# A change to a kernel

A Trainium2 kernel in raw Bass. Each change is traced through the code before it is run; then its result is given, and at the end why.

## The inputs

From the reference program:

~~~python
kernel_name = 'mk_seq_preln_d2_jaxref_r8_7530a3'
~~~

The reference program's inputs, by name, type and shape:

~~~text
L0_attn_h: float32 [4, 1024, 128]
L0_attn_Wqvk: float32 [128, 384]
L0_attn_Wo: float32 [128, 128]
L0_ffn_router_w: float32 [128, 8]
L0_ffn_gate_proj: float32 [8, 128, 352]
L0_ffn_up_proj: float32 [8, 128, 352]
L0_ffn_down_proj: float32 [8, 352, 128]
L1_attn_w_q: float32 [128, 128]
L1_attn_w_k: float32 [128, 32]
L1_attn_w_v: float32 [128, 32]
L1_attn_w_o: float32 [128, 128]
L1_attn_g: float32 [128]
L1_ffn_W1: float32 [128, 512]
L1_ffn_b1: float32 [512]
L1_ffn_quantum_phases: float32 [512]
L1_ffn_quantum_weights_real: float32 [512]
L1_ffn_quantum_weights_imag: float32 [512]
L1_ffn_W2: float32 [512, 128]
L1_ffn_b2: float32 [128]
~~~

## The kernel

This version passes the check below. Parts that the changes do not touch are left out, as marked.

~~~python
from contextlib import ExitStack
import numpy as np
import concourse.bass as bass
from concourse import mybir
F32 = mybir.dt.float32
BF16 = mybir.dt.bfloat16
ALU = mybir.AluOpType
ACT = mybir.ActivationFunctionType
AX = mybir.AxisListType.X
P = 128
B, S, D = 4, 1024, 128
H, HD, KV = 16, 8, 4
T = B * S // P
GT = 4
NG = T // GT
GW = GT * P
E, F0 = 8, 352
FCH = [(0, 128), (128, 128), (256, 96)]
F1 = 512
FC = F1 // P
LN_EPS = 1e-5
RMS_EPS = float(np.finfo(np.float32).eps)
SCALE = 1.0 / float(np.sqrt(D))
MASKED = -1e30
NQ = B * 4
SPL = 3
CROSS = SPL * SPL * HD
KROWS = CROSS + SPL
SLOTS = 4
PR = 8
HALF = 512
TWO_PI = 2.0 * np.pi
C1 = 6.28125
C2 = float(TWO_PI - C1)
ROUND = 12582912.0
PI_IN = 3.1415925
AT_ONE = 1
class Chain:
    def __init__(self, eng, sem, own_wait=False):
        self.eng, self.sem, self.start, self.n, self.own_wait = eng, sem, 0, 0, own_wait
    def done(self, ins):
        self.n += 1
        ins.then_inc(self.sem, 1)
        self.eng.wait_ge(self.sem, self.start + self.n)
        if self.own_wait:
            self.eng.nop(nofuse=True)
    def loop(self, turn, each):
        self.first = self.start + self.n
        self.start, self.n = self.first + turn * each, 0
    def end_loop(self, turns, each):
        assert self.n == each, (self.n, each)
        self.start, self.n = self.first + turns * each, 0
class Heads:
    def __init__(self, causal, letters):
        self.causal = causal
        self.groups = [(h, t) for h in range(2) for t in range(8) if not causal or t // 4 <= h]
        self.G = len(self.groups)
        self.last_of_half = [max(m for m, (h, _) in enumerate(self.groups) if h == half) for half in range(2)]
        self.events = self.order(letters)
    def cols(self, m):
        h, t = self.groups[m]
        return max(0, P * t - HALF * h) if self.causal else 0
    def diagonal(self, m):
        h, t = self.groups[m]
        return self.causal and t // 4 == h
    def keys(self, i):
        return P * (i + 1) if self.causal else S
# ... lines 68 to 88 left out
ORDERS = [
# ... lines 90 to 92 left out
LAYERS = [Heads(True, ORDERS[0]), Heads(False, ORDERS[1])]
QUAD_LOADS = 2 * SPL * SPL + 1
def build(nc, h_in, Wqvk, Wo0, router_w, gate_proj, up_proj, down_proj, w_q, w_k, w_v, w_o, g_rms,
          W1, b1, phases, w_real, w_imag, W2, b2, rope, out):
    q_parts = [nc.dram_tensor(f"q_parts{l}", (SPL, P, B * S), BF16, kind="Internal").ap() for l in range(2)]
    k_parts = [nc.dram_tensor(f"k_parts{l}", (SPL, r, B * S), BF16, kind="Internal").ap()
# ... lines 99 to 101 left out
    with ExitStack() as ctx:
        def sb(name, shape, dt=F32):
            return ctx.enter_context(nc.sbuf_tensor(name, shape, dt))
        def sem(name):
            return ctx.enter_context(nc.semaphore(name))
# ... lines 107 to 109 left out
        Q = sb("Q", [P, SLOTS, 4, S], BF16)
        K = sb("K", [P, SLOTS, 4, S], BF16)
        V = sb("V", [P, SLOTS, 8, 4 * (HD + 1)])
# ... lines 113 to 149 left out
        BT = T // B
# ... lines 151 to 171 left out
        ew = sb("ew", [P, T, E])
        lower = sb("lower", [P, E, E])
        ra = sb("ra", [P, GT, E])
        rb = sb("rb", [P, GT, E])
        rc = sb("rc", [P, GT, E])
        r1 = sb("r1", [P, GT])
        r2 = sb("r2", [P, GT])
        cmp1 = sb("cmp1", [P, GT, E, E])
        cmp2 = sb("cmp2", [P, GT, E, E])
        tc1 = sb("tc1", [P, FC])
# ... lines 182 to 186 left out
        coef = sb("coef", [P, FC])
        argb = sb("argb", [P, FC])
        y = sb("y", [P, GT, D])
        ps = ctx.enter_context(nc.psum_tensor("ps", [P, 8, 512], F32))
        def score_a(n):
            return ps[:, 2 * n:2 * n + 2, :].rearrange("p b n -> p (b n)")
        PV_BANK, MISC = 6, 7
        x_in = [sem(f"x_in{b}") for b in range(B)]
        wqvk_in, w_in = sem("wqvk_in"), sem("w_in")
        consts = sem("consts")
        vec, pool_own = sem("vector_own"), sem("gpsimd_own")
        names = ("normed", "turned", "h_ready", "stats", "stats_ready", "rstd_ready", "q_out", "k_out", "v_out",
                 "qk_sb", "v_taken", "hi_done", "rest_done", "mid_done", "split_done", "scores", "max_done", "negmax_ready", "negmaxT_psum",
                 "negmaxT_ready", "negmax_rows", "scoresT", "exp_done", "pv_done", "o_copied", "o_turned",
                 "attn_done")
        from_one = ("rstd_ready", "qk_sb", "v_taken", "rest_done", "split_done", "o_copied", "o_turned",
                    "attn_done")
        s = [{n: sem(f"{n}{l}") for n in names} for l in range(2)]
        for l in range(2):
            s[l]["parts_written"] = [sem(f"parts_written{l}_{half}") for half in range(2)]
        loaded = [[sem(f"loaded{l}_{k}") for k in range(SLOTS)] for l in range(2)]
        pre = {n: sem("pre_" + n) for n in
               ("attn_staged", "a_turned", "a_ready", "wo_out", "stats", "rstd", "normed", "turned", "h_ready",
                "logits", "shifted", "exped", "weights")}
        moe = {n: sem("moe_" + n) for n in ("gate", "up", "silu", "mul", "down", "acc")}
        ff = {n: sem("ff_" + n) for n in
              ("attn_staged", "a_turned", "a_ready", "wo_out", "added", "stats", "rstd", "normed", "turned", "h_ready",
               "hidden", "arg", "hid", "turns", "reduced", "sine", "mixed", "relu", "y_out", "y_ready", "stored")}
        theta = {n: sem("theta_" + n) for n in ("reduced", "sines", "coef")}
        weights = [
            (wo0[:, :], Wo0), (wr[:, :], router_w),
            (wg[:, :, :], gate_proj.rearrange("e d f -> d e f")), (wu[:, :, :], up_proj.rearrange("e d f -> d e f")),
            *[(wd[0:w, c, :, :], down_proj[:, f:f + w, :].rearrange("e f d -> f e d")) for c, (f, w) in enumerate(FCH)],
            (wq1[:, :], w_q), (wk1[:, :], w_k), (wv1[:, :], w_v), (wo1[:, :], w_o), (gcol[:, :], g_rms),
            (w1[:, :], W1), (w2[:, :, :], W2.rearrange("(c p) d -> p c d", p=P)), (b1c[:, :], b1),
            (th[:, :], phases), (wrl[:, :], w_real), (wim[:, :], w_imag),
            (b2r[:, :], b2.rearrange("(a d) -> a d", a=1).broadcast_to([P, D])), (ropeT[:, :], rope),
        ]
        starting = [s[l][n] for l in range(2) for n in from_one] + [moe["down"]] + \
            [ff[n] for n in ("arg", "y_ready", "a_turned", "stored")]
        block = ctx.enter_context(nc.Block())
        def apart(eng):
            eng.nop(nofuse=True)
        @block.sync
        def _(sp):
            for b in range(B):
                tiles = slice(b * BT, (b + 1) * BT)
                sp.dma_start(x[:, tiles, :], x_dram[:, tiles, :]).then_inc(x_in[b], 16)
            for semaphore in starting:
                sp.sem_inc(semaphore, 1)
            sp.sem_inc(ff["y_out"], FC)
            for l in range(2):
                sl = s[l]
                def load(b, q):
                    for a in range(SPL):
                        heads = q_parts[l][a, :, bass.ts(b, S)].rearrange("(h i) n -> i h n", i=HD)
                        heads = heads[:, 4 * q:4 * q + 4, :] if l == 0 else heads[:, q:H:KV, :]
                        for r in range(SPL):
                            row = (a * SPL + r) * HD
                            sp.dma_start(Q[row:row + HD, q, :, :], heads).then_inc(loaded[l][q], 16)
                            keys = k_parts[l][r, :, bass.ts(b, S)].rearrange("(h i) n -> i h n", i=HD)
                            keys = keys[:, 4 * q:4 * q + 4, :] if l == 0 else keys[:, q:q + 1, :]
                            sp.dma_start(K[row:row + HD, q, 0:keys.shape[1], :], keys).then_inc(loaded[l][q], 16)
                    w = (HD + 1) * (4 if l == 0 else 1)
                    sp.dma_start(V[:, q, :, 0:w], v1[:, bass.ts(b, 8), w * q:w * q + w]).then_inc(loaded[l][q], 16)
                def negmax_rows(q, g):
                    sp.wait_ge(sl["negmaxT_ready"], g + 1)
                    for c in range(SPL):
                        sp.dma_start(Q[CROSS + c:CROSS + c + 1, q, :, :].rearrange("c j (i n) -> c (j i) n", n=P),
                                     negmaxT[32 * c:32 * c + 32, :]).then_inc(sl["negmax_rows"], 16)
                sp.wait_ge(consts, 6)
                sp.wait_ge(sl["v_taken"], 2 + AT_ONE)
                for half in range(2):
                    sp.wait_ge(sl["parts_written"][half], 32)
                for q in range(2):
                    load(0, q)
                sp.wait_ge(sl["v_taken"], NG + AT_ONE)
                for half in range(2):
                    sp.wait_ge(sl["parts_written"][half], 32 * (NG // 2))
                load(0, 2)
                negmax_rows(0, 0)
                def batch(b, final):
                    for q in range(4):
                        g = 4 * b + q
                        if q == 0 or not final:
                            sp.wait_ge(sl["o_turned"], 2 * g + AT_ONE)
                            load(b if q == 0 else b + 1, (q + 3) % 4)
                        if q < 3 or not final:
                            negmax_rows((q + 1) % 4, g + 1)
                with sp.Fori(0, B - 1) as b:
                    batch(b, False)
                batch(B - 1, True)
            with sp.Fori(0, NG) as u:
                sp.wait_ge(ff["y_ready"], u + 1 + AT_ONE)
                sp.dma_start(out_dram[:, bass.ts(u, GT), :], y[:, :, :]).then_inc(ff["stored"], 16)
            sp.wait_ge(ff["stored"], 16 * NG + AT_ONE)
        @block.gpsimd
        def _(pool):
# ... lines 285 to 291 left out
            for m in (ident, identb):
                pool.affine_select(out=m[:, :], in_=m[:, :], compare_op=ALU.not_equal, fill=1.0, base=0,
                                   pattern=[[-1, P]], channel_multiplier=1).then_inc(consts, 1)
            pool.affine_select(out=causal[:, :], in_=causal[:, :], compare_op=ALU.is_ge, fill=MASKED, base=0,
                               pattern=[[-1, P]], channel_multiplier=1).then_inc(consts, 1)
            pool.affine_select(out=lower[:, :, :], in_=lower[:, :, :], compare_op=ALU.is_ge, fill=1.0, base=0,
                               pattern=[[-1, E], [1, E]], channel_multiplier=0).then_inc(consts, 1)
            pool.memset(v1[:, :, HD::HD + 1], 1.0).then_inc(consts, 1)
            pool.wait_ge(consts, 5)
            apart(pool)
            def inverse(ready, done, u):
                pool.wait_ge(ready, u + 1)
                apart(pool)
                own.done(pool.tensor_scalar(rtmp[:, :], mv[:, :, 1], LN_EPS, 1.0, ALU.add, ALU.mult))
                pool.tensor_tensor(rstd[:, :], rtmp[:, :], power[:, :], ALU.pow).then_inc(done, 1)
            def inverse_of_batches():
                for b in range(B):
                    pool.wait_ge(s[0]["stats_ready"], b + 1)
                    apart(pool)
                    tiles = slice(b * BT, (b + 1) * BT)
                    own.done(pool.tensor_scalar(rtmp_b[:, tiles], mv_all[:, tiles, 1], LN_EPS, 1.0, ALU.add, ALU.mult))
                    own.done(pool.tensor_tensor(rstd_all[:, tiles], rtmp_b[:, tiles], power_b[:, :], ALU.pow))
                    pool.sem_inc(s[0]["rstd_ready"], 1)
            def inverse_rms(u):
                pool.wait_ge(s[1]["stats_ready"], u + 1)
                apart(pool)
                var = mv1[:, :, 1]
                own.done(pool.tensor_scalar(rtmp1[:, :], var, LN_EPS, 1.0, ALU.add, ALU.mult))
                own.done(pool.tensor_tensor(rms[:, :], rtmp1[:, :], power[:, :], ALU.pow))
                own.done(pool.tensor_tensor(rtmp1[:, :], var, rms[:, :], ALU.mult))
                own.done(pool.tensor_tensor(rtmp1[:, :], rtmp1[:, :], rms[:, :], ALU.mult))
                own.done(pool.tensor_scalar(rtmp1[:, :], rtmp1[:, :], RMS_EPS, 1.0, ALU.add, ALU.mult))
                own.done(pool.tensor_tensor(rtmp1[:, :], rtmp1[:, :], power[:, :], ALU.pow))
                own.done(pool.tensor_tensor(rstd_all[:, bass.ts(u, GT)], rms[:, :], rtmp1[:, :], ALU.mult))
                pool.sem_inc(s[1]["rstd_ready"], 1)
            def write_parts(l):
                sl = s[l]
                rows_k = P if l == 0 else KV * HD
                with pool.Fori(0, NG // 2) as v:
                    for half in range(2):
                        u = 2 * v + half
                        pool.wait_ge(sl["split_done"], 2 * u + 2 + AT_ONE)
                        pool.dma_start(q_parts[l][:, :, bass.ts(u, GW)].rearrange("c p n -> p c n"),
                                       parts[:, half, 0, :, :]).then_inc(sl["parts_written"][half], 16)
                        pool.dma_start(k_parts[l][:, :, bass.ts(u, GW)].rearrange("c p n -> p c n"),
                                       parts[0:rows_k, half, 1, :, :]).then_inc(sl["parts_written"][half], 16)
            own.done(pool.memset(K[64:96, 0:2, :, :], 1.0))
            inverse_of_batches()
            pool.memset(K[64:96, 2:4, :, :], 1.0).then_inc(consts, 1)
            pool.wait_ge(consts, 6)
            apart(pool)
            write_parts(0)
            inverse(pre["stats"], pre["rstd"], 0)
            with pool.Fori(0, NG - 1) as u:
                own.loop(u, 8)
                inverse(pre["stats"], pre["rstd"], u + 1)
                inverse_rms(u)
            own.end_loop(NG - 1, 8)
            inverse_rms(NG - 1)
            write_parts(1)
            def turn_counts(u, c):
                pool.wait_ge(ff["arg"], FC * u + c + 1 + AT_ONE)
                apart(pool)
                own.done(pool.tensor_scalar(turns[:, c, :], arg[:, c, :], 1.0, ROUND, ALU.mult, ALU.add))
                pool.tensor_scalar(turns[:, c, :], turns[:, c, :], -ROUND, 1.0,
                                   ALU.add, ALU.mult).then_inc(ff["turns"], 1)
            def add_b2(u):
                pool.wait_ge(ff["stored"], 16 * u + AT_ONE)
                pool.tensor_tensor(y[:, :, :], x[:, bass.ts(u, GT), :],
                                   b2r[:, :].unsqueeze(1).broadcast_to([P, GT, D]), ALU.add)\
                    .then_inc(ff["added"], 1)
# ... lines 363 to 381 left out
        def _(pe):
            def turn(src, bank, done):
                for k in range(GT):
                    last = pe.transpose(ps[:, bank, k * P:(k + 1) * P], src[:, k, :], ident[:, :])
                last.then_inc(done, 1)
# ... lines 387 to 394 left out
                def turned(u, half):
                    pe.wait_ge(sl["normed"], u + 1)
                    turn(tokens, 4 * half, sl["turned"])
# ... lines 398 to 419 left out
            def attention(l):
# ... lines 421 to 423 left out
                def pass_a(quad, slot, j, i):
                    n = 32 * quad + 8 * j + i
                    buf = score_a(i % 2)
                    kj = j if l == 0 else 0
                    if not isinstance(n, int) or n >= 2:
                        pe.wait_ge(sl["max_done"], n - 1)
                    w = hd.keys(i)
                    for c in range(0, w, 512):
                        e = min(c + 512, w)
                        diag = hd.causal and e == w
                        last = pe.matmul(buf[:, c:e], Q[0:CROSS, slot, j, i * P:(i + 1) * P],
                                         K[0:CROSS, slot, kj, c:e], start=True, stop=not diag)
                        if diag:
                            last = pe.matmul(buf[:, w - P:w], identb[:, :], causal[:, :],
                                             start=False, stop=True)
                    last.then_inc(sl["scores"], 1)
# ... lines 440 to 452 left out
                def pv(g, q, m):
# ... lines 454 to 465 left out
                    last.then_inc(sl["pv_done"], 1)
                def negmax_turn(g, g_prev_norms):
                    pe.wait_ge(sl["negmax_ready"], g + 1)
                    pe.wait_ge(sl["attn_done"], g_prev_norms + AT_ONE)
                    pe.transpose(ps[0:SPL * 32, MISC, 0:P // 2].bitcast(BF16),
                                 negmax[:, :, :].rearrange("p c n -> p (c n)"), identb[:, :])\
                        .then_inc(sl["negmaxT_psum"], 1)
                def out_turn(g, h, turned_max):
                    pe.wait_ge(sl["o_copied"], 2 * g + h + 1 + AT_ONE)
                    pe.wait_ge(sl["attn_done"], 2 * g + h + AT_ONE)
                    pe.wait_ge(sl["negmaxT_ready"], turned_max)
                    for k in range(4):
                        last = pe.transpose(ps[:, MISC, k * P:(k + 1) * P], oT[:, k * P:(k + 1) * P], ident[:, :])
                    last.then_inc(sl["o_turned"], 1)
                def quad_loaded(b, q):
                    pe.wait_ge(loaded[l][q], 16 * QUAD_LOADS * (b + 1))
                quad_loaded(0, 0)
                for n in range(32):
                    pass_a(0, 0, n // 8, n % 8)
                quad_loaded(0, 1)
                for n in range(8):
                    pass_a(1, 1, 0, n)
                negmax_turn(0, 0)
                def batch(b, final):
                    for q in range(4):
                        g = 4 * b + q
                        more_1, more_2 = not (final and q == 3), not (final and q >= 2)
                        pe.wait_ge(sl["negmax_rows"], 16 * SPL * (g + 1))
                        for ev in hd.events:
                            if ev[0] == "B":
                                pass_b(g, q, ev[1], ev[2])
                            elif ev[0] == "A":
                                k = ev[1]
                                if k < 24 and more_1:
                                    pass_a(g + 1, (q + 1) % 4, 1 + k // 8, k % 8)
                                if k >= 24 and more_2:
                                    if k == 24:
                                        quad_loaded(b + (q >= 2), (q + 2) % 4)
                                    pass_a(g + 2, (q + 2) % 4, 0, k % 8)
                            elif ev[0] == "PV":
                                pv(g, q, ev[1])
                            elif ev[0] == "MT" and more_1:
                                negmax_turn(g + 1, 2 * g + ev[1])
                            elif ev[0] == "OT":
                                out_turn(g, ev[1], g + 1 + (ev[2] if more_1 else 0))
# ... lines 511 to 513 left out
            def prepare(u, stage):
                if stage == 0:
                    pe.wait_ge(pre["attn_staged"], u + 1)
                    pe.wait_ge(pre["h_ready"], u)
                    turn(tokens, 6, pre["a_turned"])
                elif stage == 1:
                    pe.wait_ge(pre["a_ready"], u + 1)
                    pe.wait_ge(pre["weights"], u)
                    for k in range(GT):
                        last = pe.matmul(ps[:, 7, k * D:(k + 1) * D], aT[:, k * P:(k + 1) * P], wo0[:, :],
                                         start=True, stop=True)
                    last.then_inc(pre["wo_out"], 1)
                elif stage == 2:
                    pe.wait_ge(pre["normed"], u + 1)
                    turn(tokens2, 6, pre["turned"])
                else:
                    pe.wait_ge(pre["h_ready"], u + 1)
                    for k in range(GT):
                        last = pe.matmul(ps[:, 7, k * E:(k + 1) * E], hT[:, k * P:(k + 1) * P], wr[:, :],
                                         start=True, stop=True)
                    last.then_inc(pre["logits"], 1)
            def gate_up(u, e):
                for c, (f, w) in enumerate(FCH):
# ... lines 537 to 555 left out
            def experts(u, more):
                for e in range(E):
                    gate_up(u, e)
                    if e:
                        down(u, e - 1)
                    if more and e in (1, 2, 5, 6):
                        prepare(u + 1, (1, 2, 5, 6).index(e))
                down(u, E - 1)
# ... lines 564 to 578 left out
            def ff_hidden(u, c):
                if c == 0:
                    pe.wait_ge(ff["h_ready"], u + 1)
                if not isinstance(u, int) or u > 0:
                    pe.wait_ge(ff["hid"], FC * u + c + 1 - FC)
                pe.matmul(ps[:, 2 + c, :], w1[:, c * P:(c + 1) * P], hT_all[:, bass.ts(u, GW)],
                          start=True, stop=True).then_inc(ff["hidden"], 1)
# ... lines 586 to 593 left out
            def feed_forward(u, before=True, now=True, following=True, more=True):
# ... lines 595 to 612 left out
                if now:
                    ff_out(u, 0)
            pe.wait_ge(consts, 5)
            pe.wait_ge(wqvk_in, 16)
            project(0)
            attention(0)
            pe.wait_ge(w_in, 16 * len(weights))
            for stage in range(4):
                prepare(0, stage)
# ... lines 622 to 637 left out
        def _(act):
# ... lines 639 to 658 left out
                def body(v, half, more):
                    u = 2 * v + half
                    if not isinstance(v, int) or v > 0:
                        act.wait_ge(sl["parts_written"][half], 32 * v)
                    for n in range(2):
                        r = rows[n]
                        if l == 0:
                            act.wait_ge(sl[("q_out", "k_out")[n]], u + 1)
                            src = ps[0:r, 4 * half + 1 + n, :]
                        else:
                            act.wait_ge(sl["qk_sb"], 2 * u + n + 1 + AT_ONE)
                            src = qk32[0:r, n, :]
                        act.activation(parts[0:r, half, n, 0, :], src, ACT.Copy).then_inc(sl["hi_done"], 1)
                    if more:
                        input_of(u + 2, half)
                    act.wait_ge(sl["v_out"], u + 1)
                    act.activation(v1[:, bass.ts(u, GT), 0:nh * (HD + 1)]
                                   .rearrange("p t (h i) -> p t h i", i=HD + 1)[:, :, :, 0:HD],
                                   ps[:, 4 * half + 3, 0:GT * nh * HD].rearrange("p (t h i) -> p t h i", t=GT, i=HD),
                                   ACT.Copy).then_inc(sl["v_taken"], 1)
                    for n in range(2):
                        r = rows[n]
                        act.wait_ge(sl["rest_done"], 2 * u + n + 1 + AT_ONE)
                        act.activation(parts[0:r, half, n, 1, :], rest[0:r, n, :], ACT.Copy)\
                            .then_inc(sl["mid_done"], 1)
# ... lines 684 to 695 left out
                def negmax_copy(g):
                    act.wait_ge(sl["negmaxT_psum"], g + 1)
                    if not isinstance(g, int) or g > 0:
                        act.wait_ge(sl["negmax_rows"], 16 * SPL * g)
                    act.activation(negmaxT[:, :], ps[0:SPL * 32, MISC, 0:P // 2].bitcast(BF16),
                                   ACT.Copy).then_inc(sl["negmaxT_ready"], 1)
                negmax_copy(0)
                def batch(b, final):
                    for q in range(4):
                        g = 4 * b + q
                        for ev in hd.events:
                            if ev[0] == "B":
                                m, j = ev[1], ev[2]
                                n = nB * g + 4 * m + j
                                c = hd.cols(m)
                                act.wait_ge(sl["scoresT"], n + 1)
                                if j == 0:
                                    act.wait_ge(sl["pv_done"], G * g + m + 1)
                                act.activation(probs[:, (4 * m + j) % PR, c:HALF], ps[:, 4 + j % 2, c:HALF],
                                               ACT.Exp, scale=SCALE).then_inc(sl["exp_done"], 1)
                            elif ev[0] == "OC":
                                act.wait_ge(sl["pv_done"], G * g + hd.last_of_half[ev[1]] + 3)
                                act.activation(oT[:, :], ps[:, PV_BANK, :], ACT.Copy)\
                                    .then_inc(sl["o_copied"], 1)
                            elif ev[0] == "MC" and not (final and q == 3):
                                negmax_copy(g + 1)
# ... lines 722 to 724 left out
            def prepare(u, stage):
                if stage == 0:
                    act.wait_ge(pre["a_turned"], u + 1)
                    act.activation(aT[:, :], ps[:, 6, :], ACT.Copy).then_inc(pre["a_ready"], 1)
                elif stage == 2:
                    act.wait_ge(pre["turned"], u + 1)
                    act.wait_ge(pre["logits"], u)
                    act.activation(hT[:, :], ps[:, 6, :], ACT.Copy)
                    act.activation(hT_all[:, bass.ts(u, GW)], ps[:, 6, :], ACT.Copy).then_inc(pre["h_ready"], 1)
                elif stage == 3:
                    act.wait_ge(pre["shifted"], u + 1)
                    act.activation(rb[:, :, :], ra[:, :, :], ACT.Exp).then_inc(pre["exped"], 1)
            def experts(u, more):
                for e in range(E):
                    for c, (f, w) in enumerate(FCH):
                        n = 3 * (E * u + e) + c
                        par = (3 * e + c) % 2
                        act.wait_ge(moe["gate"], n + 1)
                        act.wait_ge(moe["mul"], n + 1)
                        act.activation(gated[0:w, par, :], ps[0:w, par, :], ACT.Silu).then_inc(moe["silu"], 1)
                    if more and e in (1, 5, 7):
                        prepare(u + 1, e // 2)
            act.wait_ge(consts, 5)
            project(0)
            act.wait_ge(theta["reduced"], 1)
# ... lines 750 to 759 left out
            def ff_prepare(u, stage):
                if stage == 0:
                    act.wait_ge(ff["a_turned"], u + 1 + AT_ONE)
                    act.activation(aT[:, :], ps[:, 0, :], ACT.Copy).then_inc(ff["a_ready"], 1)
                else:
                    act.wait_ge(ff["turned"], u + 1)
                    act.activation(hT_all[:, bass.ts(u, GW)], ps[:, 7, :], ACT.Copy).then_inc(ff["h_ready"], 1)
            def hidden(u, c):
                act.wait_ge(ff["hidden"], FC * u + c + 1)
# ... lines 769 to 774 left out
            def sines(u, c):
                act.wait_ge(ff["reduced"], FC * u + c + 1)
                act.activation(arg[:, c, :], arg[:, c, :], ACT.Sin, scale=2.0 * PI_IN).then_inc(ff["sine"], 1)
            def relu(u, c):
                act.wait_ge(ff["mixed"], FC * u + c + 1)
                act.wait_ge(ff["y_out"], FC * u + c + 1)
                act.activation(act1[:, c, :], arg[:, c, :], ACT.Relu).then_inc(ff["relu"], 1)
# ... lines 782 to 801 left out
            with act.Fori(0, NG - 3) as v:
                feed_forward(v + 1)
            feed_forward(NG - 2, more=False)
            feed_forward(NG - 1, following=False, more=False)
            feed_forward(NG, now=False, following=False, more=False)
        @block.vector
        def _(dve):
            own = Chain(dve, vec)
            dve.sem_inc(moe["mul"], 2)
            dve.sem_inc(moe["acc"], 2)
            for l in range(2):
                dve.sem_inc(s[l]["pv_done"], 2)
            def reduce_angle(dst, src):
                own.done(dve.tensor_scalar(tc1[:, :], src, 1.0 / TWO_PI, ROUND, ALU.mult, ALU.add))
                own.done(dve.tensor_scalar(tc1[:, :], tc1[:, :], ROUND, None, ALU.subtract))
                own.done(dve.scalar_tensor_tensor(tc2[:, :], tc1[:, :], -C1, src, ALU.mult, ALU.add))
                own.done(dve.scalar_tensor_tensor(tc2[:, :], tc1[:, :], -C2, tc2[:, :], ALU.mult, ALU.add))
                own.done(dve.tensor_scalar(dst, tc2[:, :], PI_IN, -PI_IN, ALU.min, ALU.max))
            def phases_terms():
                dve.wait_ge(w_in, 16 * len(weights))
                reduce_angle(thr[:, :], th[:, :])
                own.done(dve.tensor_scalar(thc[:, :], thr[:, :], float(np.pi / 2), None, ALU.add))
                own.done(dve.scalar_tensor_tensor(argb[:, :], b1c[:, :], 0.1, thr[:, :], ALU.mult, ALU.add))
                own.done(dve.tensor_scalar(argb[:, :], argb[:, :], 1.0 / TWO_PI, None, ALU.mult))
                reduce_angle(thc[:, :], thc[:, :])
                dve.tensor_copy(thc[:, :], thc[:, :]).then_inc(theta["reduced"], 1)
                dve.wait_ge(theta["sines"], 2)
                own.done(dve.tensor_tensor(cos_th[:, :], cos_th[:, :], wrl[:, :], ALU.mult))
                own.done(dve.tensor_tensor(sin_th[:, :], sin_th[:, :], wim[:, :], ALU.mult))
                own.done(dve.tensor_tensor(cos_th[:, :], cos_th[:, :], sin_th[:, :], ALU.add))
                own.done(dve.scalar_tensor_tensor(coef[:, :], cos_th[:, :], 0.1, wim[:, :], ALU.mult, ALU.mult))
            def statistics(u, ready):
# ... lines 834 to 840 left out
                last.then_inc(ready, 1)
            def normalise(u, rstd_ready, dst, done):
                dve.wait_ge(rstd_ready, u + 1)
                for k in range(GT):
                    last = dve.tensor_scalar(dst[:, k, :], x[:, u * GT + k, :], mv[:, k, 0:1], rstd[:, k:k + 1],
                                             ALU.subtract, ALU.mult)
                last.then_inc(done, 1)
            def project(l):
                sl = s[l]
                rows = (P, P if l == 0 else KV * HD)
                def statistics_of_batch(b):
                    dve.wait_ge(x_in[b], 16)
                    apart(dve)
                    for k in range(BT):
                        last = dve.bn_stats(stats_b[:, k, :], x[:, b * BT + k, :])
                    own.done(last)
                    apart(dve)
                    for k in range(BT):
                        last = dve.bn_aggr(mv_all[:, b * BT + k, :], stats_b[:, k, :])
                    own.done(last)
                    dve.sem_inc(sl["stats_ready"], 1)
                def norm(u):
                    if l == 1:
                        dve.wait_ge(sl["rstd_ready"], u + 1 + AT_ONE)
                    elif isinstance(u, int) and u < 2:
                        dve.wait_ge(sl["rstd_ready"], 1 + AT_ONE)
                    if not isinstance(u, int) or u > 0:
                        dve.wait_ge(sl["turned"], u)
                    for k in range(GT):
                        last = dve.tensor_scalar(tokens[:, k, :], x[:, u * GT + k, :], mv_all[:, u * GT + k, 0:1],
                                                 rstd_all[:, bass.ds(u * GT + k, 1)], ALU.subtract, ALU.mult)
                    last.then_inc(sl["normed"], 1)
                def body(u, half, more):
                    src = [ps[0:rows[n], 4 * half + 1 + n, :] for n in range(2)]
                    if l == 1:
                        for n, out_sem in enumerate(("q_out", "k_out")):
                            dve.wait_ge(sl[out_sem], u + 1)
                            dve.wait_ge(sl["rest_done"], 2 * u + AT_ONE)
                            dve.tensor_tensor(qk32[0:rows[n], n, :], src[n], ropeT[0:rows[n], half * GW:(half + 1) * GW],
                                              ALU.mult).then_inc(sl["qk_sb"], 1)
                            src[n] = qk32[0:rows[n], n, :]
                        if more:
                            norm(u + 2)
                    dve.wait_ge(sl["split_done"], 2 * u + AT_ONE)
                    for n in range(2):
                        dve.wait_ge(sl["hi_done"], 2 * u + n + 1)
                        dve.tensor_tensor(rest[0:rows[n], n, :], src[n], parts[0:rows[n], half, n, 0, :], ALU.subtract)\
                            .then_inc(sl["rest_done"], 1)
                    if l == 0 and more:
                        norm(u + 2)
                    for n in range(2):
                        dve.wait_ge(sl["mid_done"], 2 * u + n + 1)
                        dve.tensor_tensor(parts[0:rows[n], half, n, 2, :], rest[0:rows[n], n, :],
                                          parts[0:rows[n], half, n, 1, :], ALU.subtract).then_inc(sl["split_done"], 1)
                if l == 0:
                    statistics_of_batch(0)
                norm(0)
                norm(1)
                if l == 0:
                    for b in range(1, B):
                        statistics_of_batch(b)
                    dve.wait_ge(sl["rstd_ready"], B + AT_ONE)
                with dve.Fori(0, NG // 2 - 1) as v:
                    for half in range(2):
                        body(2 * v + half, half, True)
                for half in range(2):
                    body(NG - 2 + half, half, False)
            def attention(l):
                sl, hd = s[l], LAYERS[l]
                def row_max(quad, j, i, par):
                    n = 32 * quad + 8 * j + i
                    dve.wait_ge(sl["scores"], n + 1)
                    dve.tensor_reduce(rowmax[:, par, 8 * j + i:8 * j + i + 1], score_a(i % 2)[:, 0:hd.keys(i)],
                                      AX, ALU.max).then_inc(sl["max_done"], 1)
                def negmax_split(g, par):
                    dve.wait_ge(sl["max_done"], 32 * g + 32)
                    if not isinstance(g, int) or g > 0:
                        dve.wait_ge(sl["negmaxT_psum"], g)
                    mx = rowmax[:, par, :]
                    own.done(dve.tensor_scalar(negmax[:, 0, :], mx, -1.0, None, ALU.mult))
                    own.done(dve.scalar_tensor_tensor(negrest[:, :], mx, -1.0, negmax[:, 0, :],
                                                      ALU.mult, ALU.subtract))
                    own.done(dve.tensor_copy(negmax[:, 1, :], negrest[:, :]))
                    dve.tensor_tensor(negmax[:, 2, :], negrest[:, :], negmax[:, 1, :], ALU.subtract)\
                        .then_inc(sl["negmax_ready"], 1)
                def normalise_out(g, b, q, h):
                    dve.wait_ge(sl["o_turned"], 2 * g + h + 1 + AT_ONE)
                    o = ps[:, MISC, :].rearrange("p (k j c) -> p k j c", k=4, c=32)
                    own.done(dve.reciprocal(rden[:, :, :], o[:, :, :, HD]))
                    dst = attn[:, bass.ds(8 * b + 4 * h, 4), :]
                    dst = dst.rearrange("p k (a c i) -> p k a c i", a=4, c=4)
                    dst = dst[:, :, q, :, :] if l == 0 else dst[:, :, :, q, :]
                    dve.tensor_tensor(dst, o[:, :, :, 0:HD], rden[:, :, :].unsqueeze(3).broadcast_to([P, 4, 4, HD]),
                                      ALU.mult).then_inc(sl["attn_done"], 1)
                for n in range(32):
                    row_max(0, n // 8, n % 8, 0)
                for n in range(8):
                    row_max(1, 0, n, 1)
                negmax_split(0, 0)
                def batch(b, final):
                    for q in range(4):
                        g = 4 * b + q
                        more_1, more_2 = not (final and q == 3), not (final and q >= 2)
                        for ev in hd.events:
                            if ev[0] == "A":
                                k = ev[1]
                                if k < 24 and more_1:
                                    row_max(g + 1, 1 + k // 8, k % 8, (q + 1) % 2)
                                if k >= 24 and more_2:
                                    row_max(g + 2, 0, k % 8, q % 2)
                                if k == 23 and more_1:
                                    negmax_split(g + 1, (q + 1) % 2)
                            elif ev[0] == "ON":
                                normalise_out(g, b, q, ev[1])
# ... lines 955 to 959 left out
                batch(B - 1, True)
            def over_e(a):
                return a.unsqueeze(2).broadcast_to([P, GT, E])
            def prepare(u, stage):
                if stage == 0:
                    dve.tensor_copy(tokens[:, :, :], attn[:, bass.ts(u, GT), :]).then_inc(pre["attn_staged"], 1)
                elif stage == 1:
                    dve.wait_ge(pre["wo_out"], u + 1)
                    xs = x[:, bass.ts(u, GT), :]
                    own.done(dve.tensor_tensor(xs, xs, ps[:, 7, :].rearrange("p (t d) -> p t d", t=GT), ALU.add))
                    statistics(u, pre["stats"])
                elif stage == 2:
                    dve.wait_ge(pre["stats"], u + 1)
                    normalise(u, pre["rstd"], tokens2, pre["normed"])
                elif stage == 3:
                    dve.wait_ge(pre["logits"], u + 1)
                    lg = ps[:, 7, 0:GT * E].rearrange("p (t e) -> p t e", t=GT)
                    own.done(dve.tensor_reduce(r1[:, :], lg, AX, ALU.max))
                    dve.tensor_tensor(ra[:, :, :], lg, over_e(r1[:, :]), ALU.subtract).then_inc(pre["shifted"], 1)
                else:
                    dve.wait_ge(pre["exped"], u + 1)
                    own.done(dve.tensor_reduce(r1[:, :], rb[:, :, :], AX, ALU.add))
                    own.done(dve.reciprocal(r2[:, :], r1[:, :]))
                    own.done(dve.tensor_tensor(rb[:, :, :], rb[:, :, :], over_e(r2[:, :]), ALU.mult))
                    mine = rb[:, :, :].unsqueeze(3).broadcast_to([P, GT, E, E])
                    other = rb[:, :, :].unsqueeze(2).broadcast_to([P, GT, E, E])
                    dve.tensor_tensor(cmp1[:, :, :, :], other, mine, ALU.is_gt)
                    own.done(dve.tensor_tensor(cmp2[:, :, :, :], other, mine, ALU.is_equal))
                    own.done(dve.tensor_tensor(cmp2[:, :, :, :], cmp2[:, :, :, :],
                                               lower[:, :, :].unsqueeze(1).broadcast_to([P, GT, E, E]), ALU.mult))
                    own.done(dve.tensor_tensor(cmp1[:, :, :, :], cmp1[:, :, :, :], cmp2[:, :, :, :], ALU.add))
                    own.done(dve.tensor_reduce(ra[:, :, :], cmp1[:, :, :, :], AX, ALU.add))
                    own.done(dve.scalar_tensor_tensor(rc[:, :, :], ra[:, :, :], 2.0, rb[:, :, :],
                                                      ALU.is_lt, ALU.mult))
                    own.done(dve.tensor_reduce(r1[:, :], rc[:, :, :], AX, ALU.add))
                    own.done(dve.reciprocal(r2[:, :], r1[:, :]))
                    dve.tensor_tensor(ew[:, bass.ts(u, GT), :], rc[:, :, :], over_e(r2[:, :]), ALU.mult)\
                        .then_inc(pre["weights"], 1)
            def multiply(u, e):
                for c, (f, w) in enumerate(FCH):
                    n = 3 * (E * u + e) + c
                    par = (3 * e + c) % 2
                    if c == 0 and e:
                        dve.wait_ge(moe["down"], E * u + e - 1 + AT_ONE)
                    dve.wait_ge(moe["silu"], n + 3)
                    dve.wait_ge(moe["up"], n + 1)
                    dve.tensor_tensor(acts[0:w, e % 2, c, :], ps[0:w, 2 + par, :], gated[0:w, par, :], ALU.mult)\
                        .then_inc(moe["mul"], 1)
            def accumulate(u, e):
                n = E * u + e
                dve.wait_ge(moe["down"], n + 1 + AT_ONE)
                dve.wait_ge(moe["acc"], n + 2)
                if e == 0:
                    dve.wait_ge(pre["weights"], u + 1)
                for k in range(GT):
                    xs = x[:, u * GT + k, :]
                    last = dve.scalar_tensor_tensor(xs, ps[:, 4 + e % 2, k * D:(k + 1) * D],
                                                    ew[:, u * GT + k, e:e + 1], xs, ALU.mult, ALU.add)
                last.then_inc(moe["acc"], 1)
            def statistics_rms(u):
                dve.wait_ge(s[1]["rstd_ready"], u + AT_ONE)
                dve.wait_ge(moe["acc"], E * u + E + 2)
                apart(dve)
                for k in range(GT):
                    last = dve.bn_stats(stats[:, k, :], x[:, u * GT + k, :])
                own.done(last)
                apart(dve)
                for k in range(GT):
                    last = dve.bn_aggr(mv1[:, k, :], stats[:, k, :])
                own.done(last)
                dve.tensor_copy(mv_all[:, bass.ts(u, GT), :], mv1[:, :, :]).then_inc(s[1]["stats_ready"], 1)
            def experts(u, more):
                for e in range(E):
                    multiply(u, e)
                    if e:
                        accumulate(u, e - 1)
                    if more and e in (0, 3, 4, 6):
                        prepare(u + 1, (0, 3, 4, 6).index(e))
                    if e == 0:
                        prepare(u, 4)
                accumulate(u, E - 1)
                statistics_rms(u)
            project(0)
            phases_terms()
            attention(0)
            dve.wait_ge(s[0]["attn_done"], 2 * NQ + AT_ONE)
            for stage in range(4):
                prepare(0, stage)
            chain = 2 + 11 + 2
            with dve.Fori(0, NG - 1) as u:
                own.loop(u, chain)
                experts(u, True)
            own.end_loop(NG - 1, chain)
            experts(NG - 1, False)
            dve.wait_ge(moe["acc"], E * NG + 2)
            project(1)
            attention(1)
            dve.wait_ge(s[1]["attn_done"], 2 * NQ + AT_ONE)
            def ff_prepare(u, stage):
                if stage == 0:
                    dve.wait_ge(ff["a_turned"], u + AT_ONE)
                    dve.tensor_copy(tokens[:, :, :], attn[:, bass.ts(u, GT), :]).then_inc(ff["attn_staged"], 1)
                elif stage == 1:
                    xs = x[:, bass.ts(u, GT), :]
                    dve.wait_ge(ff["wo_out"], u + 1)
                    own.done(dve.tensor_tensor(xs, xs, ps[:, 1, :].rearrange("p (t d) -> p t d", t=GT), ALU.add))
                    statistics(u, ff["stats"])
                else:
# ... lines 1068 to 1071 left out
            def reduced(u, c):
                dve.wait_ge(ff["turns"], FC * u + c + 1)
                dve.tensor_tensor(arg[:, c, :], arg[:, c, :], turns[:, c, :], ALU.subtract)\
                    .then_inc(ff["reduced"], 1)
            def mixed(u, c):
                dve.wait_ge(ff["sine"], FC * u + c + 1)
                a = arg[:, c, :]
                dve.scalar_tensor_tensor(a, a, coef[:, c:c + 1], hid[:, c, :], ALU.mult, ALU.add)\
                    .then_inc(ff["mixed"], 1)
            def finish(u):
                dve.wait_ge(ff["y_out"], FC * u + 2 * FC)
                dve.wait_ge(ff["added"], u + 1)
                dve.tensor_tensor(y[:, :, :], y[:, :, :], ps[:, 6, :].rearrange("p (t d) -> p t d", t=GT),
                                  ALU.add).then_inc(ff["y_ready"], 1)
            def feed_forward(u, before=True, now=True, following=True, more=True):
                for c in range(FC):
# ... lines 1088 to 1111 left out
_INS = ["L0_attn_h", "L0_attn_Wqvk", "L0_attn_Wo", "L0_ffn_router_w", "L0_ffn_gate_proj", "L0_ffn_up_proj",
# ... lines 1113 to 1115 left out
def rope_table():
    i = np.arange(HD)
    theta = np.power(np.float32(10000.0), (-2.0 * (i // 2) / HD).astype(np.float32))
    angle = np.arange(S, dtype=np.float32)[:, None] * theta[None, :]
    sign = np.where(np.arange(S) % 2 == 1, -1.0, 1.0).astype(np.float32)
    factor = np.cos(angle) + sign[:, None] * np.sin(angle)
    return np.ascontiguousarray(np.tile(factor.T, (H, 1)), dtype=np.float32)
_COLUMNS = {"L1_attn_g", "L1_ffn_b1", "L1_ffn_quantum_phases", "L1_ffn_quantum_weights_real",
            "L1_ffn_quantum_weights_imag"}
def kernel(**inputs):
# ... lines 1126 to 1129 left out
    for name, a in [(n, inputs[n]) for n in _INS] + [("rope", rope_table())]:
# ... lines 1131 to 1133 left out
        args.append(nc.dram_tensor(f"in_{name}_dram", a.shape, mybir.dt.from_np(a.dtype), kind="ExternalInput").ap())
    out = nc.dram_tensor("out_0_dram", (B, S, D), F32, kind="ExternalOutput").ap()
# ... lines 1136 to 1139 left out
~~~

## The check

Each version is built for the chip and then run in the instruction-level simulator with its race detector on. The run must end, and the outputs must be finite and agree with the reference within bounds. A version can fail by a data race, a semaphore race, a deadlock, NaN or inf, wrong values, a read of memory that it has not written, or a refusal by the build. The simulator fills memory that was never written with NaN and refuses most reads of bytes that still belong to an earlier tile.

## Change 1, to the kernel above

~~~diff
--- before.py
+++ after.py
@@ -34,6 +34,7 @@
 C2 = float(TWO_PI - C1)
 ROUND = 12582912.0
 PI_IN = 3.1415925
+TWO_ONES = float(np.uint32(0x3F803F80).view(np.float32))
 AT_ONE = 1
 class Chain:
     def __init__(self, eng, sem, own_wait=False):
@@ -193,7 +194,8 @@
         PV_BANK, MISC = 6, 7
         x_in = [sem(f"x_in{b}") for b in range(B)]
         wqvk_in, w_in = sem("wqvk_in"), sem("w_in")
-        consts = sem("consts")
+        consts, k_ones = sem("consts"), sem("k_ones")
+        rstd_first = sem("rstd_first")
         vec, pool_own = sem("vector_own"), sem("gpsimd_own")
         names = ("normed", "turned", "h_ready", "stats", "stats_ready", "rstd_ready", "q_out", "k_out", "v_out",
                  "qk_sb", "v_taken", "hi_done", "rest_done", "mid_done", "split_done", "scores", "max_done", "negmax_ready", "negmaxT_psum",
@@ -207,7 +209,7 @@
         loaded = [[sem(f"loaded{l}_{k}") for k in range(SLOTS)] for l in range(2)]
         pre = {n: sem("pre_" + n) for n in
                ("attn_staged", "a_turned", "a_ready", "wo_out", "stats", "rstd", "normed", "turned", "h_ready",
-                "logits", "shifted", "exped", "weights")}
+                "logits", "shifted", "exped", "ranked", "weights")}
         moe = {n: sem("moe_" + n) for n in ("gate", "up", "silu", "mul", "down", "acc")}
         ff = {n: sem("ff_" + n) for n in
               ("attn_staged", "a_turned", "a_ready", "wo_out", "added", "stats", "rstd", "normed", "turned", "h_ready",
@@ -225,6 +227,8 @@
         starting = [s[l][n] for l in range(2) for n in from_one] + [moe["down"]] + \
             [ff[n] for n in ("arg", "y_ready", "a_turned", "stored")]
         block = ctx.enter_context(nc.Block())
+        def ones_rows(a, b):
+            return K[64:96, a:b, :, :].rearrange("p s j n -> p (s j n)").bitcast(F32)
         def apart(eng):
             eng.nop(nofuse=True)
         @block.sync
@@ -254,7 +258,7 @@
                     for c in range(SPL):
                         sp.dma_start(Q[CROSS + c:CROSS + c + 1, q, :, :].rearrange("c j (i n) -> c (j i) n", n=P),
                                      negmaxT[32 * c:32 * c + 32, :]).then_inc(sl["negmax_rows"], 16)
-                sp.wait_ge(consts, 6)
+                sp.wait_ge(k_ones, 2)
                 sp.wait_ge(sl["v_taken"], 2 + AT_ONE)
                 for half in range(2):
                     sp.wait_ge(sl["parts_written"][half], 32)
@@ -311,7 +315,7 @@
                     tiles = slice(b * BT, (b + 1) * BT)
                     own.done(pool.tensor_scalar(rtmp_b[:, tiles], mv_all[:, tiles, 1], LN_EPS, 1.0, ALU.add, ALU.mult))
                     own.done(pool.tensor_tensor(rstd_all[:, tiles], rtmp_b[:, tiles], power_b[:, :], ALU.pow))
-                    pool.sem_inc(s[0]["rstd_ready"], 1)
+                    pool.sem_inc(rstd_first if b == 0 else s[0]["rstd_ready"], 1)
             def inverse_rms(u):
                 pool.wait_ge(s[1]["stats_ready"], u + 1)
                 apart(pool)
@@ -335,11 +339,9 @@
                                        parts[:, half, 0, :, :]).then_inc(sl["parts_written"][half], 16)
                         pool.dma_start(k_parts[l][:, :, bass.ts(u, GW)].rearrange("c p n -> p c n"),
                                        parts[0:rows_k, half, 1, :, :]).then_inc(sl["parts_written"][half], 16)
-            own.done(pool.memset(K[64:96, 0:2, :, :], 1.0))
+            own.done(pool.memset(ones_rows(0, 2), TWO_ONES))
+            pool.sem_inc(k_ones, 1)
             inverse_of_batches()
-            pool.memset(K[64:96, 2:4, :, :], 1.0).then_inc(consts, 1)
-            pool.wait_ge(consts, 6)
-            apart(pool)
             write_parts(0)
             inverse(pre["stats"], pre["rstd"], 0)
             with pool.Fori(0, NG - 1) as u:
@@ -484,8 +486,9 @@
                     pass_a(0, 0, n // 8, n % 8)
                 quad_loaded(0, 1)
                 for n in range(8):
+                    if n == 3:
+                        negmax_turn(0, 0)
                     pass_a(1, 1, 0, n)
-                negmax_turn(0, 0)
                 def batch(b, final):
                     for q in range(4):
                         g = 4 * b + q
@@ -808,6 +811,7 @@
         def _(dve):
             own = Chain(dve, vec)
             dve.sem_inc(moe["mul"], 2)
+            dve.memset(ones_rows(2, 4), TWO_ONES).then_inc(k_ones, 1)
             dve.sem_inc(moe["acc"], 2)
             for l in range(2):
                 dve.sem_inc(s[l]["pv_done"], 2)
@@ -863,7 +867,7 @@
                     if l == 1:
                         dve.wait_ge(sl["rstd_ready"], u + 1 + AT_ONE)
                     elif isinstance(u, int) and u < 2:
-                        dve.wait_ge(sl["rstd_ready"], 1 + AT_ONE)
+                        dve.wait_ge(rstd_first, 1)
                     if not isinstance(u, int) or u > 0:
                         dve.wait_ge(sl["turned"], u)
                     for k in range(GT):
@@ -893,13 +897,12 @@
                         dve.tensor_tensor(parts[0:rows[n], half, n, 2, :], rest[0:rows[n], n, :],
                                           parts[0:rows[n], half, n, 1, :], ALU.subtract).then_inc(sl["split_done"], 1)
                 if l == 0:
-                    statistics_of_batch(0)
+                    for b in range(B):
+                        statistics_of_batch(b)
                 norm(0)
                 norm(1)
                 if l == 0:
-                    for b in range(1, B):
-                        statistics_of_batch(b)
-                    dve.wait_ge(sl["rstd_ready"], B + AT_ONE)
+                    dve.wait_ge(sl["rstd_ready"], B - 1 + AT_ONE)
                 with dve.Fori(0, NG // 2 - 1) as v:
                     for half in range(2):
                         body(2 * v + half, half, True)
@@ -934,9 +937,9 @@
                                       ALU.mult).then_inc(sl["attn_done"], 1)
                 for n in range(32):
                     row_max(0, n // 8, n % 8, 0)
+                negmax_split(0, 0)
                 for n in range(8):
                     row_max(1, 0, n, 1)
-                negmax_split(0, 0)
                 def batch(b, final):
                     for q in range(4):
                         g = 4 * b + q
@@ -988,13 +991,15 @@
                     own.done(dve.tensor_tensor(cmp2[:, :, :, :], cmp2[:, :, :, :],
                                                lower[:, :, :].unsqueeze(1).broadcast_to([P, GT, E, E]), ALU.mult))
                     own.done(dve.tensor_tensor(cmp1[:, :, :, :], cmp1[:, :, :, :], cmp2[:, :, :, :], ALU.add))
-                    own.done(dve.tensor_reduce(ra[:, :, :], cmp1[:, :, :, :], AX, ALU.add))
-                    own.done(dve.scalar_tensor_tensor(rc[:, :, :], ra[:, :, :], 2.0, rb[:, :, :],
-                                                      ALU.is_lt, ALU.mult))
-                    own.done(dve.tensor_reduce(r1[:, :], rc[:, :, :], AX, ALU.add))
-                    own.done(dve.reciprocal(r2[:, :], r1[:, :]))
-                    dve.tensor_tensor(ew[:, bass.ts(u, GT), :], rc[:, :, :], over_e(r2[:, :]), ALU.mult)\
-                        .then_inc(pre["weights"], 1)
+                    dve.tensor_reduce(ra[:, :, :], cmp1[:, :, :, :], AX, ALU.add).then_inc(pre["ranked"], 1)
+            def expert_weights(u):
+                dve.wait_ge(pre["ranked"], u + 1)
+                own.done(dve.scalar_tensor_tensor(rc[:, :, :], ra[:, :, :], 2.0, rb[:, :, :],
+                                                  ALU.is_lt, ALU.mult))
+                own.done(dve.tensor_reduce(r1[:, :], rc[:, :, :], AX, ALU.add))
+                own.done(dve.reciprocal(r2[:, :], r1[:, :]))
+                dve.tensor_tensor(ew[:, bass.ts(u, GT), :], rc[:, :, :], over_e(r2[:, :]), ALU.mult)\
+                    .then_inc(pre["weights"], 1)
             def multiply(u, e):
                 for c, (f, w) in enumerate(FCH):
                     n = 3 * (E * u + e) + c
@@ -1031,6 +1036,8 @@
             def experts(u, more):
                 for e in range(E):
                     multiply(u, e)
+                    if e == 1:
+                        expert_weights(u)
                     if e:
                         accumulate(u, e - 1)
                     if more and e in (0, 3, 4, 6):
@@ -1045,7 +1052,7 @@
             dve.wait_ge(s[0]["attn_done"], 2 * NQ + AT_ONE)
             for stage in range(4):
                 prepare(0, stage)
-            chain = 2 + 11 + 2
+            chain = 2 + 10 + 2
             with dve.Fori(0, NG - 1) as u:
                 own.loop(u, chain)
                 experts(u, True)
~~~

### Trace

1. The diff in order.
- `TWO_ONES`: the float32 whose bits are 0x3F803F80.
- New semaphores `k_ones` and `rstd_first`, and a new `pre["ranked"]`.
- `ones_rows(a, b)`: float32 view of K partitions 64:96, slots a:b.
- SP waits `k_ones` 2 in place of `consts` 6.
- Pool's first rstd increment goes to `rstd_first`.
- Pool memsets slots 0:2 through the view; its memset of 2:4 and `wait_ge(consts, 6)` with `apart` are removed.
- PE: `negmax_turn(0, 0)` moves from after eight `pass_a(1, 1, 0, n)` to before n == 3.
- DVE memsets slots 2:4 and increments `k_ones`.
- DVE: all four `statistics_of_batch` precede `norm(0)`; the waits become `rstd_first` 1 and `rstd_ready` B-1+1.
- DVE: `negmax_split(0, 0)` moves before the eight `row_max(1, 0, n, 1)`.
- Router tail split off into `expert_weights(u)` at e == 1; `chain` 15 becomes 14.

2. Does the view write the right bits? A bf16 1.0 is 0x3F80, so each float32 word holds two ones. The float is about 1.0019, finite, and survives the trip through a Python float exactly. K is [128, 4, 4, 1024] bf16; two slots are contiguous, 8192 elements, hence 4096 words, with slot 2 starting at element 8192 (16384 bytes, 4-byte aligned relative to K). The view spans partitions 64 to 95, one quadrant. Both DVE and Pool may write SBUF. Slots 0:2 and 2:4 together cover what the two old memsets covered.

3. Could a load overwrite K rows before a memset lands? Loads write rows (3a+r)*8, the last at 64:72, overlapping the memset; the ones needed by the negmax rows are 72:75. SP waits `k_ones` 2. Its only increments are Pool's `sem_inc` after `own.done(...)`, which waits for the memset, and DVE's `then_inc` on the memset itself. The value 2 therefore needs both, and no third increment exists. For l = 1 the wait is still 2 and already met. PE reads K after `quad_loaded`, behind these loads.

4. What did `consts` 6 order beyond K? The V load reads `v1`, whose ones column comes from Pool's fifth constant. Pool does `pool.wait_ge(consts, 5)` before the K memset and its `k_ones` increment, so that order survives transitively. The printed waits of PE and ACT on `consts` use 5, the new total. Pool's removed wait guarded only its own K memset; `write_parts` waits on `split_done` for its data. Pool's own count gains nothing and loses nothing, since the removed memset was not on the chain.

5. Statistics. With b = 0..3, `stats_b` is rewritten only after `own.done(last)` of the previous `bn_aggr`. `mv_all` slices are eight disjoint tiles each. Pool waits `stats_ready` b+1, increments of one engine in order. Pool reading batch 0 while DVE writes batch 1 touches different tiles.

6. Can a wait be met by the wrong increments? SP adds 1 to `s[0]["rstd_ready"]`. Pool's batches 1 to 3 may now arrive at any time relative to `norm(0)`, so the old wait of 2 would have been ambiguous. `norm(0)` and `norm(1)` use `rstd_first` 1, which has exactly one increment, after `rstd_all` tiles 0:8 are complete. They read tiles 0..3 and 4..7, inside batch 0. The later wait is 3+1 = 4, equal to SP's 1 plus Pool's 3, every increment there is. Loop norms from u = 2 follow it. Layer 1 uses `s[1]`, whose counts are unchanged. DVE statistics need only `x_in`, so Pool and DVE cannot block each other.

7. The moved max split. DVE runs row_max for n = 0..31, then `negmax_split(0, 0)` waiting `max_done` 32, satisfied by those 32. It reads `rowmax[:, 0, :]`; the next eight write parity 1. PE: n = 32 waits `max_done` 31, n = 33 waits 32, n = 34 waits 33; the last needs row_max of n = 32, which DVE runs after the split, needing `scores` 33, already issued. The split waits on nothing PE has yet to do. PE then waits `negmax_ready` 1 and `attn_done` 1 (SP's increment), and goes on with n = 35. No cycle forms.

8. Is bank 7 free at the earlier transpose? The last user in `project` is the v output of u = 7, read by ACT before its rest copy increments `mid_done`; ACT is strict FIFO. DVE's `body(7)` waits `mid_done` 16 before the attention work, and `negmax_ready` follows it. The same chain reaches the transpose at its new place. `pass_a` touches banks 0 to 3, so ACT reading bank 7 meets no PE write. The next `negmax_turn(1, ...)` follows the wait on `negmax_rows` 48, which follows the copy.

9. Does the earlier `negmax_rows(0, 0)` disturb Q? It writes rows 72:75 of slot 0, while `pass_a` reads rows 0:72, and slot 1 at that point. Disjoint. `negmax` itself is rewritten only after `negmaxT_psum` 1. The omitted parts of `attention` and `pass_b` are not touched by the diff.

10. Router split. Stage 4 ends with `ra` and increments `ranked`; `expert_weights(u)` waits `ranked` u+1 (u = 0: 1; u = 4: 5; u = 7: 8), one increment per u, so the read of `ra` is ordered. Between them runs only `multiply(u, 1)`, which writes `acts`. Are `ra`, `rb`, `r1` overwritten meanwhile? Stage 3 of u+1 runs at e == 6, and ACT writes `rb` after `shifted`. Both come after the own waits in `expert_weights`. `cmp1` is next written a trip later.

11. Readers of `weights`. `accumulate(u, 0)` waits u+1 and follows `expert_weights(u)` at e == 1 in program order. PE's stage 1 for u+1 waits `weights` u+1 at its e == 2. DVE gets there after `multiply(u, 1)`, which needs `silu`, `up` from PE's `gate_up(u, 1)`, issued earlier. Its down wait for e = 1 is E*u + 1, the previous trip's downs. Nothing feeds back from PE's stage 1 to it.

12. Chain count. Stage 1 plus `statistics` was 2 by the old constant, stage 3 gives 1, stage 4 gave 10 (sum 11), `statistics_rms` 2. Stage 4 now has r1, r2, rb, cmp2, cmp2, cmp1 = 6, and `expert_weights` has rc, r1, r2 = 3. So 6+3+1 = 10, and `2 + 10 + 2` = 14 satisfies `assert self.n == each`. The last trip is outside the loop.

13. Semaphores: 27*2 + 4 + 8 + 14 + 6 + 21 + 3 + 4 + 7 = 121 in printed code, against the 256 on the core that the Trainium skill's overview gives, of which some are reserved. No buffer is added.

14. Weighing: no fault was found. The riskiest new access is DVE's memset of K slots 2:4 against SP's loads, closed by `sp.wait_ge(k_ones, 2)`; the second is `norm(0)` with later batches outstanding, closed by `rstd_first`. The remaining doubt lies in unprinted lines that may mention `consts` or aliasing. The forecast is that the version passes.

Verdict before the run: it passes the check (chance of passing: 91 in 100).

### Result

The version passed the check.

## Why change 1 passed

A near version failed with a semaphore race:

~~~text
SemaphoreRace: DVE (I-13742) waits for semaphore $115 rstd_ready0 >= 2, which can be met by SP (I-56) (incremented it to 1), Pool (I-800) (incremented it to 2) and also by Pool (I-800) (incremented it to 2), Pool (I-809) (incremented it to 3), Pool (I-818) (incremented it to 4): on hardware the wait may pass after either.
~~~

From that version to this one:

~~~diff
--- before.py
+++ after.py
@@ -196,4 +196,5 @@
         wqvk_in, w_in = sem("wqvk_in"), sem("w_in")
         consts, k_ones = sem("consts"), sem("k_ones")
+        rstd_first = sem("rstd_first")
         vec, pool_own = sem("vector_own"), sem("gpsimd_own")
         names = ("normed", "turned", "h_ready", "stats", "stats_ready", "rstd_ready", "q_out", "k_out", "v_out",
@@ -315,5 +316,5 @@
                     own.done(pool.tensor_scalar(rtmp_b[:, tiles], mv_all[:, tiles, 1], LN_EPS, 1.0, ALU.add, ALU.mult))
                     own.done(pool.tensor_tensor(rstd_all[:, tiles], rtmp_b[:, tiles], power_b[:, :], ALU.pow))
-                    pool.sem_inc(s[0]["rstd_ready"], 1)
+                    pool.sem_inc(rstd_first if b == 0 else s[0]["rstd_ready"], 1)
             def inverse_rms(u):
                 pool.wait_ge(s[1]["stats_ready"], u + 1)
@@ -867,5 +868,5 @@
                         dve.wait_ge(sl["rstd_ready"], u + 1 + AT_ONE)
                     elif isinstance(u, int) and u < 2:
-                        dve.wait_ge(sl["rstd_ready"], 1 + AT_ONE)
+                        dve.wait_ge(rstd_first, 1)
                     if not isinstance(u, int) or u > 0:
                         dve.wait_ge(sl["turned"], u)
@@ -902,5 +903,5 @@
                 norm(1)
                 if l == 0:
-                    dve.wait_ge(sl["rstd_ready"], B + AT_ONE)
+                    dve.wait_ge(sl["rstd_ready"], B - 1 + AT_ONE)
                 with dve.Fori(0, NG // 2 - 1) as v:
                     for half in range(2):
~~~

The place most likely to break is the wait in front of `norm(0)` and `norm(1)`. In the kernel before the change, DVE ran only `statistics_of_batch(0)` before them. Pool's increments for batches 1 to 3 need `stats_ready` of 2 or more, so they came after that wait, and `rstd_ready` 2 could only be SP's 1 plus Pool's first. The change moves all four `statistics_of_batch` calls in front, so nothing holds Pool's later increments back.

The near version kept the wait on `rstd_ready0 >= 2`. Its message names SP (I-56) and Pool I-800 as one way to meet it, and Pool I-800, I-809, I-818 as another. The rule, where every increment adds 1 as here: a wait races with an increment that it did not count when that increment is ordered neither after the wait nor after the increments that the wait counted. Pool's I-809 and I-818 follow I-800, but nothing orders them after SP's increment or after the wait.

Here `pool.sem_inc(rstd_first if b == 0 else ...)` gives `rstd_first` a single increment, and `dve.wait_ge(rstd_first, 1)` can be met by it alone. The later wait, `B - 1 + AT_ONE` = 4, needs SP's 1 and Pool's 3, all there are before it.

By the printed code the near version's race looks harmless to the data: SP adds only 1, so 2 needs a Pool increment, and Pool's first follows the writing of batch 0. The message says hardware may pass after either; not run on a chip.

The trace in hindsight. The forecast was right. Step 6 decided it: it named the old wait of 2 as ambiguous once all the statistics come first, and closed it with the single increment of `rstd_first` and the total of 4. Recounted: 121 semaphores, a chain of 2 + 10 + 2 = 14, `max_done` waits 31, 32, 33 for n = 32 to 34, and `mid_done` 16 in `body(7)`. Steps 8, 9 and 12 lean partly on left-out lines of `project`, `attention` and `statistics`. The pass settles, for the simulator, the doubt of step 14 about unprinted uses of `consts` and aliasing.

To carry over. When producers' work is moved ahead of a wait on a counting semaphore, list every increment that may now arrive before that wait. If more increments than its value are possible, and one of them is not ordered after those that the wait counts, see whether the first event has a semaphore of its own and whether the later totals were lowered to match.
